# A change to a kernel

A Trainium2 kernel in raw Bass. Each change is traced through the code before it is run; then its result is given, and at the end why.

## The inputs

The reference program's inputs, by name, type and shape:

~~~text
L0_attn_x: float32 [8, 1024, 512]
L0_attn_time_decay: float32 [512]
L0_attn_time_first: float32 [512]
L0_attn_time_mix_k: float32 [1, 1, 512]
L0_attn_time_mix_v: float32 [1, 1, 512]
L0_attn_time_mix_r: float32 [1, 1, 512]
L0_attn_Wk: float32 [512, 512]
L0_attn_Wv: float32 [512, 512]
L0_attn_Wr: float32 [512, 512]
L0_attn_Wo: float32 [512, 512]
L0_ffn_scores: float32 [2048, 8]
L0_ffn_expert_weights: float32 [2048, 2]
L0_ffn_top_experts: int32 [2048, 2]
L0_ffn_w1: float32 [512, 4096]
L0_ffn_w2: float32 [4096, 512]
L0_c: float32 [8, 512]
L0_wmod: float32 [512, 3072]
~~~

## The kernel

This version passes the check below. Parts that the changes do not touch are left out, as marked.

~~~python
# ... lines 1 to 3 stand in the diff
P = 128
F32 = mybir.dt.float32
F32R = mybir.dt.float32r
ALU = mybir.AluOpType
ACT = mybir.ActivationFunctionType
EPS = 1e-5
# ... lines 10 to 15 stand in the diff
TT_ = ST // P
STEPS = B * T // ST
NTOK = 2048
FT = 4
FH = 4096
GROUPS = FH // (FT * P)
CHUNKS = NTOK // ST
TOKT = NTOK // P
MK, MV, MR, MO = range(4)
SPLIT = 2
SCALE1, SHIFT1, SCALE2, SHIFT2 = range(4)
def attention(nc, io, per, scratch, out):
    with ExitStack() as ctx:
        def sb(name, shape, dt=F32):
            return ctx.enter_context(nc.sbuf_tensor(name, shape, dt))
        def sem(name):
            return ctx.enter_context(nc.semaphore(name))
        xin = sb("xin", [P, 2, TT_, C])
        xres = sb("xres", [P, TT_, C])
        gate = sb("gate", [P, C])
        bn6 = sb("bn6", [P, TT_, 6])
        mv = sb("mv", [P, TT_, 2])
        lnv = sb("lnv", [P, TT_])
        rstd = sb("rstd", [P, TT_])
        nmr = sb("nmr", [P, TT_])
        mod = sb("mod", [P, 2, CT])
        hT = sb("hT", [P, CT, ST + 1])
        mix_hi = sb("mix_hi", [P, SPLIT, CT, ST], F32R)
        mix_lo = sb("mix_lo", [P, SPLIT, CT, ST], F32R)
        whole = sb("whole", [P, 2, CT, ST])
        mix = [whole[:, 0], whole[:, 1], whole[:, 1]]
        state = sb("state", [P, 2, 3, 2, ST + 1])
        k_bufs = sb("k_bufs", [P, 2, 2, ST])
# ... lines 49 to 60 stand in the diff
        c_in = gate[0:B, :]
        chan_rows = state_bufs[0:5 * CT, 0, 0, 0:P]
        w_raw = [t[:].rearrange("p a b c -> p (a b) c") for t in (k_bufs, vb, r_bufs)] + [wo_ga[:]]
        wmod1 = whole[:].rearrange("p m c t -> p (m c t)").rearrange("p (k n) -> p k n", k=CT)
        wmod_ga = yT[:, 1]
        wmod_gb = xres
        mod_rows = ha[0:B, 0:2, :]
        gate_rows, gate_abs = wo_ga[0:B, 0:2, :], wo_ga[0:B, 2:4, :]
        pair1 = state[:, 1].rearrange("p a i t -> p (a i t)")
        silu_exp, silu_den, silu_rec = (
            pair1[:, i * CT * B:(i + 1) * CT * B].rearrange("p (c b) -> p c b", c=CT) for i in range(3))
        siluT = per["siluT"]
        chan_ps = misc[:, 0, 0:5 * CT]
        cT_ps = misc[:, 1, 0:CT * B].rearrange("p (k b) -> p k b", k=CT)
        wmod2 = xin[:].rearrange("p h t c -> p (h t) c").rearrange("p (k q) c -> p k q c", k=CT)
        mod2_rows = whole[0:B, 0, 0:2, :]
        mod2_ps = proj[1][:, 1, 0:2 * CT * B].rearrange("p (q c b) -> p q c b", q=2, c=CT)
        mod1_ps = proj[1][:, 0, 0:2 * CT * B].rearrange("p (q c b) -> p q c b", q=2, c=CT)
        c_loaded = sem("c_loaded")
        chan_loaded = sem("chan_loaded")
# ... lines 81 to 86 left out
        eps_ready = sem("eps_ready")
        chan_in_psum = sem("chan_in_psum")
        chan_ready = sem("chan_ready")
        const_ready = sem("const_ready")
# ... lines 91 to 110 left out
        wt_even = sem("wt_even")
        wt_odd = sem("wt_odd")
        x_loaded = [sem("x_loaded0"), sem("x_loaded1")]
        xres_loaded = sem("xres_loaded")
        gate_loaded = sem("gate_loaded")
        out_stored = sem("out_stored")
        mod_ready = sem("mod_ready")
        bn_ready = sem("bn_ready")
        mv_ready = sem("mv_ready")
        lnv_ready = sem("lnv_ready")
        rstd_ready = sem("rstd_ready")
        nmr_ready = sem("nmr_ready")
        xn_ready = sem("xn_ready")
        xnT_in_psum = sem("xnT_in_psum")
        shift_ready = sem("shift_ready")
        hT_ready = sem("hT_ready")
        mixprod_ready = sem("mixprod_ready")
        mixsum_ready = sem("mixsum_ready")
        mixhi_ready = sem("mixhi_ready")
        mixlo_ready = sem("mixlo_ready")
# ... lines 131 to 159 stand in the diff
        o_in_psum = sem("o_in_psum")
        wo_ready = sem("wo_ready")
        res_ready = sem("res_ready")
        x_rows = io["x"].rearrange("(s t p) c -> s p t c", t=TT_, p=P)
        out_rows = out.rearrange("(s t p) c -> s p t c", t=TT_, p=P)
        block = ctx.enter_context(nc.Block())
        def over_batches(eng, batch):
            batch(0, first=True, last=False)
            with eng.Fori(1, B - 1) as b:
                batch(b, first=False, last=False)
            batch(B - 1, first=False, last=True)
        @block.sync
        def _(sp):
            def load_x(b, h):
                s = b * 2 + h
                sp.dma_start(xin[:, h], x_rows[bass.ds(s, 1)].rearrange("o p t c -> (o p) t c")
                             ).then_inc(x_loaded[h], 16)
            def load_gate(b):
                sp.dma_start(gate[:], scratch["gates"][0, bass.ds(b, 1), :].to_broadcast([P, C])
                             ).then_inc(gate_loaded, 16)
# ... lines 180 to 215 left out
                        load_x(b + 1 + h, 1 - h)
                    if left == 0 and h == 0:
                        sp.wait_ge(xnT_in_psum, STEPS * 4)
                        sp.dma_start(wmod2.rearrange("p k q c -> p k (q c)"), wmod_rows[:, :, 3 * C:5 * C]
                                     ).then_inc(wmod2_loaded, 16)
                    if not (first and h == 0):
                        residual(s - 1, not first)
            batch(0, True, 2)
            with sp.Fori(1, B - 2) as b:
                batch(b, False, 2)
            batch(B - 2, False, 1)
            batch(B - 1, False, 0)
            step = STEPS - 1
            sp.wait_ge(out_stored, step * 16)
            sp.dma_start(xres[:], x_rows[step]).then_inc(xres_loaded, 16)
            for t in range(TT_):
                sp.wait_ge(res_ready, step * 4 + t + 1)
                sp.dma_start(out_rows[step, :, t], xres[:, t]).then_inc(out_stored, 16)
            sp.wait_ge(out_stored, (step + TT_) * 16)
        @block.gpsimd
# ... lines 236 to 241 stand in the diff
        @block.scalar
        def _(act):
            def transposed_weights(m):
                for c in range(0, CT, 1 if m < SPLIT else 2):
                    act.wait_ge(wt_in_psum, 4 * m + c + 1)
                    if m < SPLIT:
                        nc.scalar.activation(per["wT_hi"][:, m, c, :], proj[2][:, c % 2], ACT.Copy
                                             ).then_inc(wt_hi_ready, 1)
                    else:
                        nc.scalar.activation(per["wT"][:, m - SPLIT, c, :], proj[2][:, 0], ACT.Copy
                                             ).then_inc(wt_even, 1)
            def rstd_of(s):
                act.wait_ge(mv_ready, s * 4 + 4)
                nc.scalar.activation(lnv[:], mv[:, :, 1], ACT.Ln, bias=per["eps"][:, 0:1]).then_inc(lnv_ready, 1)
                act.wait_ge(lnv_ready, s + 1)
                nc.scalar.activation(rstd[:], lnv[:], ACT.Exp, scale=-0.5).then_inc(rstd_ready, 1)
            def normalise(s, h):
                act.wait_ge(nmr_ready, s + 1)
                for t in range(TT_):
                    nc.scalar.activation(xin[:, h, t], xin[:, h, t], ACT.Identity, bias=nmr[:, t:t + 1],
                                         scale=rstd[:, t:t + 1]).then_inc(xn_ready, 1)
            def modulate(s, b, cs, first_step):
# ... lines 264 to 267 left out
                for c in cs:
                    act.wait_ge(xnT_in_psum, s * 4 + c + 1)
                    nc.scalar.activation(hT[:, c, 1:ST + 1], misc[:, c % 2], ACT.Identity,
                                         bias=mod[:, SHIFT1, c:c + 1], scale=mod[:, SCALE1, c:c + 1]
                                         ).then_inc(hT_ready, 1)
            def mixprods(s, m, cs, old):
                if m == 0 and old:
                    act.wait_ge(mixlo_ready, s * 2 * SPLIT - 2)
                if m == 1 and old:
                    act.wait_ge(in_psum[2], s * 2)
                if m == 2:
                    act.wait_ge(mixlo_ready, s * 2 * SPLIT + 4)
                for c in cs:
                    if m == 0:
                        act.wait_ge(hT_ready, s * 4 + c + 1)
                    nc.scalar.activation(mix[m][:, c], hT[:, c, 1:ST + 1], ACT.Copy,
                                         scale=per["chan"][:, m, c:c + 1]).then_inc(mixprod_ready, 1)
            def mix_leading(s, m, old):
                if old:
                    act.wait_ge(in_psum[m], s * 2)
                for k in range(0, CT, 2):
                    act.wait_ge(mixsum_ready, s * 12 + 4 * m + k + 2)
                    nc.scalar.activation(mix_hi[:, m, k:k + 2], mix[m][:, k:k + 2], ACT.Copy).then_inc(mixhi_ready, 1)
            def evacuate_kv(u, q, m, old):
                act.wait_ge(in_psum[m], u + 1)
                if old and m == 0:
                    act.wait_ge(kp_ready, u)
                if old and m == 1:
                    act.wait_ge(y_ready, u - 1)
                nc.scalar.activation(kb if m == 0 else vb[:, q], proj[m][:], ACT.Copy
                                     ).then_inc(k_ready if m == 0 else v_ready, 1)
# ... lines 299 to 309 stand in the diff
                    c = 2 * p + i
                    nc.scalar.activation(e1[:, i], kp[:, i], ACT.Relu, bias=per["neg_w"][:, c:c + 1]
                                         ).then_inc(e1_arg, 1)
                    nc.scalar.activation(ha[:, i], kp[:, i], ACT.Relu, bias=per["w"][:, c:c + 1], scale=-1.0
                                         ).then_inc(ha_arg, 1)
                act.wait_ge(e1_arg, u * 2 + 2)
# ... lines 316 to 347 stand in the diff
            normalise(0, 0)
            act.wait_ge(mod_rows_in_psum, 1)
            nc.scalar.activation(mod_rows[:, 0], proj[1][0:B, 0], ACT.Copy).then_inc(mod_rows_ready, 1)
            modulate(0, 0, range(CT), True)
            mixprods(0, 0, range(CT), False)
            transposed_weights(2)
            mix_leading(0, 0, False)
            mixprods(0, 1, range(CT), False)
            transposed_weights(3)
            mix_leading(0, 1, False)
            mixprods(0, 2, range(CT), False)
            rstd_of(1)
            evacuate_kv(0, 0, 0, False)
# ... lines 361 to 367 stand in the diff
                    u = b * 4 + 2 * h
                    ahead = not (last and h == 1)
                    nb = b + h
                    behind = not (first and h == 0)
                    if ahead:
                        modulate(s + 1, nb, range(0, 2), False)
                    evacuate_r(u, behind)
                    if ahead:
                        mixprods(s + 1, 0, range(0, 2), True)
                    log_den(u)
                    evacuate_kv(u + 1, 1, 0, True)
                    if ahead:
                        modulate(s + 1, nb, range(2, 4), False)
                    inverse(u)
                    if ahead:
                        mixprods(s + 1, 0, range(2, 4), True)
                    state_weights(u + 1, 1)
                    if ahead:
                        mix_leading(s + 1, 0, True)
# ... lines 387 to 393 stand in the diff
                        rstd_of(s + 2)
                    evacuate_r(u + 1, True)
                    if ahead:
                        evacuate_kv(u + 2, 0, 0, True)
                        mixprods(s + 1, 2, range(CT), True)
                    log_den(u + 1)
                    if not last:
                        normalise(s + 2, h)
                    inverse(u + 1)
# ... lines 403 to 409 stand in the diff
                nc.scalar.activation(mod2_rows[:, q], proj[0][0:B, q], ACT.Copy).then_inc(mod2_rows_ready, 1)
        @block.tensor
        def _(pe):
            def transposes(s, h, cs, old):
                pe.wait_ge(xn_ready, s * 4 + 4)
                for c in cs:
                    if c >= 2:
                        pe.wait_ge(hT_ready, s * 4 + c - 1)
                    elif old:
                        pe.wait_ge(res_ready, s * 4 - 9 + c)
                    for t in range(TT_):
                        last = nc.tensor.transpose(misc[:, c % 2, t * P:(t + 1) * P], xin[:, h, t, c * P:(c + 1) * P],
                                                   per["ident"][:])
                    last.then_inc(xnT_in_psum, 1)
            def project(s, h, p, u, ms, old):
                for m in ms:
                    if m < SPLIT:
                        pe.wait_ge(mixlo_ready, s * 2 * SPLIT + 2 * m + 2)
# ... lines 428 to 434 stand in the diff
                            if m < SPLIT:
                                hi, lo = (per[w][:, m, c, d * P:(d + 1) * P] for w in ("wT_hi", "wT_lo"))
                                nc.tensor.matmul(proj[m][:, i], hi, mix_hi[:, m, c], start=(c == 0), stop=False)
                                nc.tensor.matmul(proj[m][:, i], hi, mix_lo[:, m, c], start=False, stop=False)
                                last = nc.tensor.matmul(proj[m][:, i], lo, mix_hi[:, m, c], start=False,
                                                        stop=(c == CT - 1))
                            else:
                                last = nc.tensor.matmul(proj[m][:, i], per["wT"][:, m - SPLIT, c, d * P:(d + 1) * P],
                                                        mix[m][:, c], start=(c == 0), stop=(c == CT - 1))
                    last.then_inc(in_psum[m], 1)
            def out_project(s, b, h, ts, ahead):
                pe.wait_ge(wo_ready, b * 4 + 4)
                pe.wait_ge(y_ready, s * 2 + 2)
                for t in ts:
                    if t >= 2:
                        pe.wait_ge(res_ready, s * 4 + t - 1)
                    elif ahead:
                        pe.wait_ge(hT_ready, s * 4 + 8 + t + 3)
                    else:
                        pe.wait_ge(res_ready, s * 4 - 1 + t)
                    for c in range(CT):
                        last = nc.tensor.matmul(misc[:, t % 2], yT[:, h, c, t * P:(t + 1) * P], wo_ga[:, c],
                                                start=(c == 0), stop=(c == CT - 1))
                    last.then_inc(o_in_psum, 1)
            def transpose_weights(m):
                pe.wait_ge(w_loaded[m], 16)
                for c in range(CT):
# ... lines 462 to 466 left out
                    for t in range(CT):
                        last = nc.tensor.transpose(proj[2][:, c % 2, t * P:(t + 1) * P],
# ... lines 469 to 492 left out
            modulation(proj[1][0:B, SCALE1], wmod1, 1).then_inc(mod_rows_in_psum, 1)
            modulation(proj[1][0:B, SHIFT1], wmod1, 0).then_inc(mod_rows_in_psum, 1)
# ... lines 495 to 540 left out
            pe.wait_ge(k_ready, STEPS * 2)
            for q in range(2):
                for k in range(CT):
                    last = nc.tensor.matmul(proj[0][0:B, q], siluT[:, k, :], wmod2[:, k, 1 - q], start=(k == 0),
                                            stop=(k == CT - 1))
                last.then_inc(mod2_rows_in_psum, 1)
            pe.wait_ge(v_ready, STEPS * 2)
# ... lines 548 to 555 left out
        def _(dve):
            def stats(s, h, x_count, ts, old):
                if old:
# ... lines 559 to 565 left out
            def neg_mean_rstd(s, old):
                if old:
# ... lines 568 to 570 left out
                nc.vector.scalar_tensor_tensor(out=nmr[:], in0=mv[:, :, 0], scalar=-1.0, in1=rstd[:],
                                               op0=ALU.mult, op1=ALU.mult).then_inc(nmr_ready, 1)
            def shift(s, h, first_step):
# ... lines 574 to 577 left out
                else:
                    dve.wait_ge(hT_ready, s * 4)
                    nc.vector.tensor_copy(hT[:, :, 0], hT[:, :, ST]).then_inc(shift_ready, 1)
# ... lines 581 to 585 left out
            def add_shifted(s, m, cs):
                for c in cs:
# ... lines 588 to 590 left out
                    nc.vector.scalar_tensor_tensor(out=mix[m][:, c], in0=hT[:, c, 0:ST],
                                                   scalar=per["one_less_mix"][:, m, c:c + 1], in1=mix[m][:, c],
                                                   op0=ALU.mult, op1=ALU.add).then_inc(mixsum_ready, 1)
# ... lines 594 to 598 left out
            def state_start(u, p, h):
                st = state[:, p]
                if h == 0:
                    nc.vector.memset(st[:, 0, :, 0], NEG_HUGE).then_inc(init_ready, 1)
                    nc.vector.memset(st[:, 1:3, :, 0], 0.0).then_inc(init_ready, 1)
                else:
                    nc.vector.tensor_copy(st[:, 0, :, 0], st[:, 0, :, ST]).then_inc(init_ready, 1)
                    nc.vector.tensor_copy(st[:, 1:3, :, 0], st[:, 1:3, :, ST]).then_inc(init_ready, 1)
            def running_max(u, p):
                st = state[:, p]
                dve.wait_ge(k_ready, u + 1)
                dve.wait_ge(init_ready, u * 2 + 2)
                for i in range(2):
                    c = 2 * p + i
                    nc.vector.tensor_tensor_scan(st[:, 0, i, 1:ST + 1], per["w"][:, c:c + 1].to_broadcast([P, ST]),
                                                 kb[:, i], st[:, 0, i, 0:1], ALU.add, ALU.max
                                                 ).then_inc(max_ready, 1)
                dve.wait_ge(max_ready, u * 2 + 2)
                nc.vector.tensor_tensor(kp[:], kb[:], st[:, 0, :, 0:ST], ALU.subtract).then_inc(kp_ready, 1)
            def denominator_states(u, p):
                st = state[:, p]
                dve.wait_ge(ha_ready, u + 1)
                dve.wait_ge(e1_ready, u + 1)
                for i in range(2):
                    nc.vector.tensor_tensor_scan(st[:, 2, i, 1:ST + 1], e1[:, i], ha[:, i], st[:, 2, i, 0:1],
                                                 ALU.mult, ALU.add).then_inc(den_state, 1)
            def weighted_values(u, q):
                dve.wait_ge(v_ready, u + 1)
                dve.wait_ge(den_state, u * 2 + 2)
                nc.vector.tensor_tensor(ha[:], ha[:], vb[:, q], ALU.mult).then_inc(e2v_ready, 1)
            def numerator_states(u, p):
                st = state[:, p]
                dve.wait_ge(e2v_ready, u + 1)
# ... lines 632 to 667 stand in the diff
                for c in range(CT):
                    nc.vector.tensor_tensor(wo_ga[:, c], per["wT"][:, MO - SPLIT, c], gate[:], ALU.mult
                                            ).then_inc(wo_ready, 1)
            def residual(step, ts):
                for t in ts:
                    dve.wait_ge(o_in_psum, step * 4 + t + 1)
                    dve.wait_ge(xres_loaded, step * 16 + 16)
                    nc.vector.tensor_tensor(xres[:, t], misc[:, t % 2], xres[:, t], ALU.add).then_inc(res_ready, 1)
            def transposed_weights(m):
                if m < SPLIT:
                    for c in range(CT):
                        dve.wait_ge(wt_hi_ready, 4 * m + c + 1)
                        nc.vector.tensor_tensor(per["wT_lo"][:, m, c, :], proj[2][:, c % 2], per["wT_hi"][:, m, c, :],
                                                ALU.subtract).then_inc(wt_lo_ready, 1)
                else:
                    for c in range(1, CT, 2):
                        dve.wait_ge(wt_in_psum, 4 * m + c + 1)
                        nc.vector.tensor_copy(per["wT"][:, m - SPLIT, c, :], proj[2][:, 1]).then_inc(wt_odd, 1)
            def modulation_rows(ps, first_row, done):
                for q in range(2):
                    nc.vector.tensor_scalar(per["modT"][:, :, first_row + q, :].rearrange("p b c -> p c b"), ps[:, q],
                                            1.0 - q, None, ALU.add).then_inc(done, 1)
            dve.wait_ge(chan_in_psum, 1)
            nc.vector.tensor_copy(per["chan"][:].rearrange("p i c -> p (i c)"), chan_ps).then_inc(chan_ready, 1)
            dve.wait_ge(c_exp_ready, 1)
            nc.vector.tensor_scalar(silu_den[:], silu_exp[:], 1.0, None, ALU.add).then_inc(silu_step, 1)
            dve.wait_ge(silu_step, 1)
            nc.vector.reciprocal(silu_rec[:], silu_den[:]).then_inc(silu_step, 1)
            dve.wait_ge(silu_step, 2)
            nc.vector.tensor_tensor(siluT[:], cT_ps, silu_rec[:], ALU.mult).then_inc(silu_step, 1)
# ... lines 698 to 705 stand in the diff
            transposed_weights(1)
            stats(0, 0, 16, range(TT_), False)
            dve.wait_ge(bn_ready, 4)
            shift(0, 0, True)
            aggregate()
            neg_mean_rstd(0, False)
            dve.wait_ge(mod_rows_in_psum, 2)
            nc.vector.tensor_copy(mod_rows[:, 1], proj[1][0:B, 1]).then_inc(mod_rows_ready, 1)
            dve.wait_ge(mod1_in_psum, 1)
# ... lines 715 to 721 stand in the diff
            add_shifted(0, 1, range(CT))
            transposed_weights(3)
            mix_rest(0, 1, (0, 2))
            stats(1, 1, 16, range(TT_), True)
            dve.wait_ge(bn_ready, 8)
            add_shifted(0, 2, range(CT))
            aggregate()
            neg_mean_rstd(1, True)
            state_start(0, 0, 0)
            running_max(0, 0)
            def gates():
                dve.wait_ge(gates_in_psum, 1)
                nc.vector.tensor_scalar(gate_rows, misc[0:B], 0.0, 2.0, ALU.is_ge, ALU.mult).then_inc(gates_taken, 1)
                nc.vector.tensor_scalar(gate_abs, misc[0:B], -1.0, None, ALU.mult).then_inc(gates_taken, 1)
                dve.wait_ge(gates_taken, 2)
                nc.vector.scalar_tensor_tensor(out=gate_abs, in0=gate_abs, scalar=GATE_FLOOR, in1=misc[0:B],
                                               op0=ALU.max, op1=ALU.max).then_inc(gates_taken, 1)
                dve.wait_ge(gates_taken, 3)
                nc.vector.scalar_tensor_tensor(out=gate_rows, in0=gate_rows, scalar=1.0, in1=gate_abs,
                                               op0=ALU.subtract, op1=ALU.mult).then_inc(gate_rows_ready, 1)
            def batch(b, first, last):
                for h in range(2):
                    s = b * 2 + h
                    u = b * 4 + 2 * h
                    ahead = not (last and h == 1)
                    behind = not (first and h == 0)
                    if ahead:
                        if h == 1:
                            batch_mod(b + 1, True)
                        shift(s + 1, 1 - h, False)
                    if not last:
                        stats(s + 2, h, b * 16 + 32, range(0, 3), True)
                    denominator_states(u, 0)
# ... lines 755 to 766 stand in the diff
                    if ahead:
                        add_shifted(s + 1, 0, range(0, 2))
                    output(u, 0, 0, h, s, not first)
                    if ahead:
                        add_shifted(s + 1, 0, range(2, 4))
                    if not last:
                        dve.wait_ge(bn_ready, s * 4 + 12)
                    denominator_states(u + 1, 1)
                    if not last:
                        aggregate()
                    if ahead:
                        mix_rest(s + 1, 0, (0,))
                    weighted_values(u + 1, 1)
                    if ahead:
                        mix_rest(s + 1, 0, (2,))
                    numerator_states(u + 1, 1)
                    if ahead:
                        add_shifted(s + 1, 1, range(CT))
                    if behind:
                        residual(s - 1, range(0, 2))
                    if ahead:
# ... lines 788 to 804 stand in the diff
                    if behind:
                        residual(s - 1, range(2, 4))
                    else:
                        gates()
            over_batches(dve, batch)
            dve.wait_ge(mod2_in_psum, 1)
            modulation_rows(mod2_ps, SCALE2, mod2_ready)
            residual(STEPS - 1, range(TT_))
def ffn(nc, io, per, out):
    with ExitStack() as ctx:
        def sb(name, shape, dt=F32):
            return ctx.enter_context(nc.sbuf_tensor(name, shape, dt))
        def sem(name):
            return ctx.enter_context(nc.semaphore(name))
        xT_hi = sb("xT_hi", [P, CT, NTOK], F32R)
        xT_lo = sb("xT_lo", [P, CT, NTOK], F32R)
        w1_hi = sb("w1_hi", [P, 2, CT, FT * P], F32R)
        w1_lo = sb("w1_lo", [P, 2, CT, FT * P], F32R)
        w2_hi = sb("w2_hi", [P, 2, FT, C], F32R)
        w2_lo = sb("w2_lo", [P, 2, FT, C], F32R)
        wraw = sb("ffn_wraw", [P, CT, C])
        y = sb("y", [P, TOKT, C])
        h_raw = sb("h_raw", [P, 2, ST])
        h_hi = sb("h_hi", [P, 2, FT, ST], F32R)
        h_lo = sb("h_lo", [P, 2, FT, ST], F32R)
# ... lines 830 to 838 left out
        up = ctx.enter_context(nc.psum_tensor("up", [P, FT, ST], F32))
# ... lines 840 to 865 left out
        y_ready = sem("ffn_y_ready")
# ... lines 867 to 883 left out
        def _(sp):
# ... lines 885 to 903 left out
            for b in range(2):
                sp.dma_start(gate[:, b], per["gates"][1, b:b + 1, :].to_broadcast([P, C])).then_inc(gates_loaded, 16)
# ... lines 906 to 913 left out
        def _(act):
# ... lines 915 to 929 left out
            def chunk_rstd(c):
                ts = slice(4 * c, 4 * c + 4)
                act.wait_ge(mv_ready, 4 * c + 4)
                nc.scalar.activation(lnv[:, ts], mv[:, ts, 1], ACT.Ln, bias=per["eps"][:, 0:1]).then_inc(lnv_ready, 1)
                act.wait_ge(lnv_ready, c + 1)
                nc.scalar.activation(rstd[:, ts], lnv[:, ts], ACT.Exp, scale=-0.5).then_inc(rstd_ready, 1)
            def chunk_normalise(c):
                act.wait_ge(nmr_ready, c + 1)
                for t in range(4 * c, 4 * c + 4):
                    nc.scalar.activation(y[:, t], y[:, t], ACT.Identity, bias=nmr[:, t:t + 1], scale=rstd[:, t:t + 1]
                                         ).then_inc(xn_ready, 1)
            def chunk_modulate(c):
                for k in range(CT):
# ... lines 943 to 948 left out
                    nc.scalar.activation(h_raw[:, k % 2], down[:, k], ACT.Identity,
                                         bias=per["modT"][:, b, SHIFT2, k:k + 1],
                                         scale=per["modT"][:, b, SCALE2, k:k + 1]).then_inc(xT_ready, 1)
                    act.wait_ge(xT_ready, 4 * c + k + 1)
                    nc.scalar.activation(xT_hi[:, k, c * ST:(c + 1) * ST], h_raw[:, k % 2], ACT.Copy
# ... lines 954 to 986 left out
        def _(pe):
            def first_product(job, g, q, chunk, fs, prologue, group0):
                pe.wait_ge(wlo_ready[0], g * 2 + 2)
                for f in fs:
                    if not prologue:
                        pe.wait_ge(gelu_ready, job * 4 - 3 + f)
                    ft, ts = slice(f * P, (f + 1) * P), slice(chunk * ST, (chunk + 1) * ST)
# ... lines 994 to 1001 left out
            def second_product(job, g, q, hq, old):
                pe.wait_ge(hlo_ready, job * 4 + 4)
                pe.wait_ge(wlo_ready[1], g * 2 + 2)
                for t in range(TT_):
                    if old:
                        pe.wait_ge(y_ready, job * 4 - 3 + t)
# ... lines 1008 to 1047 left out
        def _(dve):
# ... lines 1049 to 1061 left out
            def accumulate(job, chunk, old):
                for t in range(TT_):
                    n = chunk * TT_ + t
                    dve.wait_ge(y_in_psum, job * 4 + t + 1)
                    if old:
                        dve.wait_ge(y_ready, job * 4 - 4 * CHUNKS + t + 1)
                    nc.vector.tensor_tensor(y[:, n], down[:, t], y[:, n], ALU.add).then_inc(y_ready, 1)
# ... lines 1069 to 1075 left out
            def chunk_neg_mean_rstd(c):
# ... lines 1077 to 1079 left out
                nc.vector.scalar_tensor_tensor(out=nmr[:, ts], in0=mv[:, ts, 0], scalar=-1.0, in1=rstd[:, ts],
                                               op0=ALU.mult, op1=ALU.mult).then_inc(nmr_ready, 1)
            def chunk_normalise(c):
                dve.wait_ge(nmr_ready, c + 1)
                for t in range(4 * c, 4 * c + 4):
                    nc.vector.tensor_scalar(y[:, t], y[:, t], rstd[:, t:t + 1], nmr[:, t:t + 1], ALU.mult, ALU.add
                                            ).then_inc(xn_late_ready, 1)
            def chunk_rest(c):
                for k in range(CT):
                    dve.wait_ge(xhi_ready, 4 * c + k + 1)
                    cs = slice(c * ST, (c + 1) * ST)
# ... lines 1091 to 1110 left out
            nc.vector.tensor_tensor(wsum[:], ew[:, :, 0], ew[:, :, 1], ALU.add).then_inc(wsum_ready, 1)
            dve.wait_ge(zero_ready, CHUNKS)
            def finish(chunk):
# ... lines 1114 to 1116 left out
                for n in range(4 * chunk, 4 * chunk + 4):
                    dve.wait_ge(y_ready, (GROUPS - 1) * CHUNKS * 4 + n + 1)
                    nc.vector.scalar_tensor_tensor(out=y[:, n], in0=y[:, n], scalar=wsum[:, n:n + 1],
                                                   in1=gate[:, n // (T // P)], op0=ALU.mult, op1=ALU.mult
                                                   ).then_inc(scaled_ready, 1)
                    dve.wait_ge(scaled_ready, n + 1)
                    dve.wait_ge(x1_loaded[chunk % 2], chunk // 2 * 16 + 16)
                    nc.vector.tensor_tensor(y[:, n], y[:, n], x1[:, chunk % 2, n % TT_], ALU.add
                                            ).then_inc(sum_ready, 1)
            def turn(it, first, last):
                for j in range(JOBS):
                    job = it * JOBS + j
                    if not (last and j == JOBS - 1):
                        h_rest(job + 1, (j + 1) % 2, not (first and j == 0))
                    accumulate(job, j % CHUNKS, not (first and j < CHUNKS))
                    if last and j >= CHUNKS:
                        finish(j - CHUNKS)
                    if j % CHUNKS in (1, 2) and not (last and j > CHUNKS):
                        split_rest(it * 2 + j // CHUNKS + 1, (j // CHUNKS + 1) % 2, j % CHUNKS - 1)
            over_turns(dve, turn)
def adaln_rwkv_ffn(nc, io, out):
    with ExitStack() as ctx:
        def sb(name, shape, dt=F32):
            return ctx.enter_context(nc.sbuf_tensor(name, shape, dt))
        scratch = {"gates": nc.dram_tensor("gates", (2, B, C), F32, kind="Internal").ap()}
# ... lines 1142 to 1152 stand in the diff
        }
        with ExitStack() as attention_only:
            for name, count, dt in (("wT", 4 - SPLIT, F32), ("wT_hi", SPLIT, F32R), ("wT_lo", SPLIT, F32R)):
                per[name] = attention_only.enter_context(nc.sbuf_tensor(name, [P, count, CT, C], dt))
            attention(nc, io, per, scratch, out)
        ffn(nc, io, per, out)
_INS = {
    "L0_attn_x": "x", "L0_attn_time_decay": "decay", "L0_attn_time_first": "first", "L0_attn_time_mix_k": "mix_k",
    "L0_attn_time_mix_v": "mix_v", "L0_attn_time_mix_r": "mix_r", "L0_attn_Wk": "Wk", "L0_attn_Wv": "Wv",
    "L0_attn_Wr": "Wr", "L0_attn_Wo": "Wo", "L0_ffn_expert_weights": "ew", "L0_ffn_w1": "w1", "L0_ffn_w2": "w2",
    "L0_c": "c", "L0_wmod": "wmod",
}
def kernel(**inputs):
    import numpy as _np
    import concourse.bacc as _bacc
    from concourse import mybir as _mybir
    from concourse.bass_utils import run_bass_kernel_spmd as _run
    nc = _bacc.Bacc("TRN2", target_bir_lowering=False, num_devices=1, dynamic_dma_scratch_size=1024)
    arrays, io = {}, {}
    for name, short in _INS.items():
# ... lines 1173 to 1183 left out
~~~

## The check

Each version is built for the chip and then run in the instruction-level simulator with its race detector on. The run must end, and the outputs must be finite and agree with the reference within bounds. A version can fail by a data race, a semaphore race, a deadlock, NaN or inf, wrong values, a read of memory that it has not written, or a refusal by the build. The simulator fills memory that was never written with NaN and refuses most reads of bytes that still belong to an earlier tile. The race detector takes semaphore waits and drains, with what follows from them, as order. Queue order serves between TensorE's matmuls and transposes, except in the row-tile case below; on another engine it does not order a compute instruction's write after an earlier compute instruction's read, whatever the distance. It also counts as data races, when nothing orders them, two engines on one PSUM bank and 32-partition quadrant, reads included; two matmuls from different row tiles of one tiling mode into one bank and quadrant; and two Pool instructions in which different Q7 cores both read or both write the same 16 partitions, the cores being counted from each operand's start partition. A wait on an engine's compute instruction covers its earlier compute instructions. Most reads of SBUF or PSUM bytes last written under another tensor's name are refused, padding included.

## Change 1, to the kernel above

~~~diff
--- before.py
+++ after.py
@@ -1,3 +1,4 @@
+import math
 from contextlib import ExitStack
 import concourse.bass as bass
 from concourse import mybir
@@ -10,6 +11,9 @@
 LN_EXP_SET = 6
 NEG_HUGE = -1e38
 GATE_FLOOR = 0.25
+OUT_CAP = 2.0 ** 34
+R_FLOOR = -29.0
+LOG_SCALE = 2.0 ** -20
 B, T, C = 8, 1024, 512
 CT = C // P
 ST = 512
@@ -49,12 +53,11 @@
         kb, kp = k_bufs[:, 0], k_bufs[:, 1]
         vb = sb("vb", [P, 2, 2, ST])
         r_bufs = sb("r_bufs", [P, 2, 2, ST])
-        mb, eb = r_bufs[:, 0], r_bufs[:, 1]
+        er = r_bufs[:, 0]
         wo_ga = sb("wo_ga", [P, CT, C])
         state_bufs = sb("state_bufs", [P, 2, 2, ST])
         e1, ha = state_bufs[:, 0], state_bufs[:, 1]
-        out_weights = sb("out_weights", [P, 2, 2, ST])
-        ga, gb = out_weights[:, 0], out_weights[:, 1]
+        gw = sb("out_weight", [P, 2, ST])
         yT = sb("yT", [P, 2, CT, ST])
         proj = [ctx.enter_context(nc.psum_tensor(f"proj{m}", [P, 2, ST], F32)) for m in range(3)]
         misc = ctx.enter_context(nc.psum_tensor("misc", [P, 2, ST], F32))
@@ -131,29 +134,23 @@
         in_psum = [sem("k_in_psum"), sem("v_in_psum"), sem("r_in_psum")]
         k_ready = sem("k_ready")
         v_ready = sem("v_ready")
-        m_ready = sem("m_ready")
-        absr_ready = sem("absr_ready")
-        eb_ready = sem("eb_ready")
+        r_taken = sem("r_taken")
+        er_ready = sem("er_ready")
         init_ready = sem("init_ready")
         max_ready = sem("max_ready")
         kp_ready = sem("kp_ready")
         e1_arg = sem("e1_arg")
         ha_arg = sem("ha_arg")
-        ga_arg = sem("ga_arg")
-        gb_arg = sem("gb_arg")
         e1_ready = sem("e1_ready")
         ha_ready = sem("ha_ready")
-        ga_ready = sem("ga_ready")
-        gb_ready = sem("gb_ready")
+        gw_ready = sem("gw_ready")
         den_state = sem("den_state")
         e2v_ready = sem("e2v_ready")
         num_state = sem("num_state")
         n2_ready = sem("n2_ready")
-        state_out = sem("state_out")
         den_ready = sem("den_ready")
         full_den_ready = sem("full_den_ready")
         log_ready = sem("log_ready")
-        logm_ready = sem("logm_ready")
         inv_ready = sem("inv_ready")
         num_ready = sem("num_ready")
         y_ready = sem("y_ready")
@@ -236,6 +233,8 @@
         def _(pool):
             pool.memset(per["ident"][:], 0.0).then_inc(ident_zero, 1)
             pool.memset(per["eps"][:], EPS).then_inc(eps_ready, 1)
+            pool.memset(per["r_floor"][:], -R_FLOOR).then_inc(eps_ready, 1)
+            pool.memset(per["log_shift"][:], math.log(LOG_SCALE)).then_inc(eps_ready, 1)
             pool.wait_ge(ident_zero, 1)
             pool.affine_select(out=per["ident"][:], in_=per["ident"][:], compare_op=ALU.not_equal, fill=1.0, base=0,
                                pattern=[[-1, P]], channel_multiplier=1).then_inc(ident_ready, 1)
@@ -299,11 +298,10 @@
             def evacuate_r(u, old):
                 act.wait_ge(in_psum[2], u + 1)
                 if old:
-                    act.wait_ge(logm_ready, u)
-                nc.scalar.activation(mb, proj[2][:], ACT.Relu, scale=-1.0).then_inc(m_ready, 1)
-                nc.scalar.activation(eb, proj[2][:], ACT.Abs).then_inc(absr_ready, 1)
-                act.wait_ge(absr_ready, u + 1)
-                nc.scalar.activation(eb, eb, ACT.Exp, scale=-1.0).then_inc(eb_ready, 1)
+                    act.wait_ge(full_den_ready, u)
+                nc.scalar.activation(er, proj[2][:], ACT.Relu, bias=per["r_floor"][:, 0:1]).then_inc(r_taken, 1)
+                act.wait_ge(r_taken, u + 1)
+                nc.scalar.activation(er, er, ACT.Exp, bias=per["r_floor"][:, 0:1], scale=-1.0).then_inc(er_ready, 1)
             def state_weights(u, p):
                 act.wait_ge(kp_ready, u + 1)
                 for i in range(2):
@@ -316,32 +314,27 @@
                 nc.scalar.activation(e1[:], e1[:], ACT.Exp, scale=-1.0).then_inc(e1_ready, 1)
                 act.wait_ge(ha_arg, u * 2 + 2)
                 nc.scalar.activation(ha[:], ha[:], ACT.Exp, scale=-1.0).then_inc(ha_ready, 1)
-            def output_weights(u, p, old):
+            def output_weight(u, p, old):
                 if old:
                     act.wait_ge(y_ready, u)
                 for i in range(2):
                     c = 2 * p + i
-                    nc.scalar.activation(ga[:, i], kp[:, i], ACT.Relu, bias=per["neg_u"][:, c:c + 1], scale=-1.0
-                                         ).then_inc(ga_arg, 1)
-                    nc.scalar.activation(gb[:, i], kp[:, i], ACT.Relu, bias=per["chan"][:, 4, c:c + 1]
-                                         ).then_inc(gb_arg, 1)
-                act.wait_ge(ga_arg, u * 2 + 2)
-                nc.scalar.activation(ga[:], ga[:], ACT.Exp, scale=-1.0).then_inc(ga_ready, 1)
-                act.wait_ge(gb_arg, u * 2 + 2)
-                nc.scalar.activation(gb[:], gb[:], ACT.Exp, scale=-1.0).then_inc(gb_ready, 1)
+                    nc.scalar.activation(gw[:, i], kp[:, i], ACT.Exp, bias=per["chan"][:, 4, c:c + 1]
+                                         ).then_inc(gw_ready, 1)
             def log_den(u):
                 act.wait_ge(full_den_ready, u + 1)
-                nc.scalar.activation(ga[:], ga[:], ACT.Ln).then_inc(log_ready, 1)
+                nc.scalar.activation(gw[:], gw[:], ACT.Ln, scale=LOG_SCALE).then_inc(log_ready, 1)
             def inverse(u):
-                act.wait_ge(logm_ready, u + 1)
-                nc.scalar.activation(ga[:], ga[:], ACT.Exp, scale=-1.0).then_inc(inv_ready, 1)
+                act.wait_ge(log_ready, u + 1)
+                nc.scalar.activation(gw[:], gw[:], ACT.Exp, bias=per["log_shift"][:, 0:1], scale=-1.0
+                                     ).then_inc(inv_ready, 1)
             act.add_instruction(mybir.InstLoadActFuncSet(name=nc.get_next_instruction_name(),
                                                          act_func_set_id=LN_EXP_SET, ins=[], outs=[]))
             act.wait_ge(cT_in_psum, 1)
             nc.scalar.activation(silu_exp[:], cT_ps, ACT.Exp, scale=-1.0).then_inc(c_exp_ready, 1)
             act.wait_ge(chan_ready, 1)
             nc.scalar.activation(per["neg_w"][:], per["chan"][:, 3, :], ACT.Exp).then_inc(decay_ready, 1)
-            act.wait_ge(eps_ready, 1)
+            act.wait_ge(eps_ready, 3)
             transposed_weights(0)
             transposed_weights(1)
             rstd_of(0)
@@ -361,7 +354,7 @@
             normalise(1, 1)
             state_weights(0, 0)
             evacuate_kv(0, 0, 1, False)
-            output_weights(0, 0, False)
+            output_weight(0, 0, False)
             def batch(b, first, last):
                 for h in range(2):
                     s = b * 2 + h
@@ -387,7 +380,7 @@
                     evacuate_kv(u + 1, 1, 1, behind)
                     if ahead:
                         mixprods(s + 1, 1, range(CT), True)
-                    output_weights(u + 1, 1, True)
+                    output_weight(u + 1, 1, True)
                     if ahead:
                         mix_leading(s + 1, 1, True)
                     if not last:
@@ -403,7 +396,7 @@
                     if ahead:
                         state_weights(u + 2, 0)
                         evacuate_kv(u + 2, 0, 1, True)
-                        output_weights(u + 2, 0, True)
+                        output_weight(u + 2, 0, True)
             over_batches(act, batch)
             for q in range(2):
                 act.wait_ge(mod2_rows_in_psum, q + 1)
@@ -428,7 +421,7 @@
                     else:
                         pe.wait_ge(mixsum_ready, s * 12 + 4 * m + 4)
                     if old:
-                        pe.wait_ge((k_ready, v_ready, absr_ready)[m], u)
+                        pe.wait_ge((k_ready, v_ready, r_taken)[m], u)
                     for i in range(2):
                         d = 2 * p + i
                         for c in range(CT):
@@ -632,36 +625,30 @@
                 for i in range(2):
                     nc.vector.tensor_tensor_scan(st[:, 1, i, 1:ST + 1], e1[:, i], ha[:, i], st[:, 1, i, 0:1],
                                                  ALU.mult, ALU.add).then_inc(num_state, 1)
-            def outputs(u, p, q):
-                st = state[:, p]
+            def weighted_output(u, q):
                 dve.wait_ge(e2v_ready, u + 1)
-                dve.wait_ge(ga_ready, u + 1)
-                nc.vector.tensor_tensor(vb[:, q], ga[:], vb[:, q], ALU.mult).then_inc(n2_ready, 1)
-                dve.wait_ge(gb_ready, u + 1)
+                dve.wait_ge(gw_ready, u * 2 + 2)
+                nc.vector.scalar_tensor_tensor(out=vb[:, q], in0=gw[:], scalar=OUT_CAP, in1=vb[:, q], op0=ALU.min,
+                                               op1=ALU.mult).then_inc(n2_ready, 1)
+            def denominator(u, p):
+                dve.wait_ge(n2_ready, u + 1)
+                nc.vector.scalar_tensor_tensor(out=gw[:], in0=gw[:], scalar=OUT_CAP, in1=state[:, p, 2, :, 0:ST],
+                                               op0=ALU.min, op1=ALU.add).then_inc(den_ready, 1)
+            def full_denominator(u):
+                dve.wait_ge(er_ready, u + 1)
+                dve.wait_ge(den_ready, u + 1)
+                nc.vector.scalar_tensor_tensor(out=gw[:], in0=er, scalar=1.0, in1=gw[:], op0=ALU.add,
+                                               op1=ALU.mult).then_inc(full_den_ready, 1)
+            def numerator(u, p, q):
+                dve.wait_ge(n2_ready, u + 1)
                 dve.wait_ge(num_state, u * 2 + 2)
-                state_part = gb.rearrange("p (o i) t -> p o i t", o=1).to_broadcast([P, 2, 2, ST])
-                nc.vector.tensor_tensor(state_bufs[:], state_part, st[:, 1:3, :, 0:ST], ALU.mult
-                                        ).then_inc(state_out, 1)
-            def denominator(u):
-                dve.wait_ge(state_out, u + 1)
-                nc.vector.tensor_tensor(ga[:], ga[:], ha[:], ALU.add).then_inc(den_ready, 1)
-            def full_denominator(u, q):
-                dve.wait_ge(eb_ready, u + 1)
-                dve.wait_ge(den_ready, u + 1)
-                nc.vector.scalar_tensor_tensor(out=ga[:], in0=eb, scalar=1.0, in1=ga[:], op0=ALU.add,
-                                               op1=ALU.mult).then_inc(full_den_ready, 1)
-                dve.wait_ge(n2_ready, u + 1)
-                nc.vector.tensor_tensor(vb[:, q], vb[:, q], e1[:], ALU.add).then_inc(num_ready, 1)
-            def log_plus_m(u):
-                dve.wait_ge(log_ready, u + 1)
-                dve.wait_ge(m_ready, u + 1)
-                nc.vector.tensor_tensor(ga[:], ga[:], mb, ALU.add).then_inc(logm_ready, 1)
+                nc.vector.tensor_tensor(vb[:, q], vb[:, q], state[:, p, 1, :, 0:ST], ALU.add).then_inc(num_ready, 1)
             def output(u, p, q, h, s, wait_free):
                 if wait_free:
                     dve.wait_ge(o_in_psum, s * 4 - 4)
                 dve.wait_ge(num_ready, u + 1)
                 dve.wait_ge(inv_ready, u + 1)
-                nc.vector.tensor_tensor(yT[:, h, 2 * p:2 * p + 2], vb[:, q], ga[:], ALU.mult).then_inc(y_ready, 1)
+                nc.vector.tensor_tensor(yT[:, h, 2 * p:2 * p + 2], vb[:, q], gw[:], ALU.mult).then_inc(y_ready, 1)
             def gate_projection(b):
                 dve.wait_ge(o_in_psum, b * 8)
                 dve.wait_ge(gate_loaded, b * 16 + 16)
@@ -698,8 +685,6 @@
             dve.wait_ge(chan_ready, 1)
             nc.vector.tensor_scalar(per["one_less_mix"][:], per["chan"][:, 0:3, :], -1.0, 1.0, ALU.mult, ALU.add
                                     ).then_inc(const_ready, 1)
-            nc.vector.tensor_scalar(per["neg_u"][:], per["chan"][:, 4, :], -1.0, None, ALU.mult
-                                    ).then_inc(const_ready, 1)
             dve.wait_ge(decay_ready, 1)
             nc.vector.tensor_scalar(per["w"][:], per["neg_w"][:], -1.0, None, ALU.mult).then_inc(const_ready, 1)
             transposed_weights(0)
@@ -715,7 +700,7 @@
             modulation_rows(mod1_ps, SCALE1, mod1_ready)
             dve.wait_ge(mod1_ready, 2)
             batch_mod(0, False)
-            dve.wait_ge(const_ready, 3)
+            dve.wait_ge(const_ready, 2)
             add_shifted(0, 0, range(CT))
             transposed_weights(2)
             mix_rest(0, 0, (0, 2))
@@ -755,12 +740,12 @@
                     weighted_values(u, 0)
                     if not last:
                         stats(s + 2, h, b * 16 + 32, range(3, TT_), True)
+                    weighted_output(u, 0)
+                    denominator(u, 0)
                     numerator_states(u, 0)
-                    outputs(u, 0, 0)
+                    full_denominator(u)
                     state_start(u + 1, 1, h)
-                    denominator(u)
-                    full_denominator(u, 0)
-                    log_plus_m(u)
+                    numerator(u, 0, 0)
                     running_max(u + 1, 1)
                     if h == 1:
                         gate_projection(b)
@@ -788,17 +773,17 @@
                         mix_rest(s + 1, 1, (0, 2))
                     if not last:
                         neg_mean_rstd(s + 2, True)
-                    outputs(u + 1, 1, 1)
+                    weighted_output(u + 1, 1)
                     if ahead:
                         state_start(u + 2, 0, 1 - h)
                         add_shifted(s + 1, 2, range(0, 1))
-                    denominator(u + 1)
+                    denominator(u + 1, 1)
                     if ahead:
                         add_shifted(s + 1, 2, range(1, 2))
-                    full_denominator(u + 1, 1)
+                    full_denominator(u + 1)
                     if ahead:
                         add_shifted(s + 1, 2, range(2, 4))
-                    log_plus_m(u + 1)
+                    numerator(u + 1, 1, 1)
                     if ahead:
                         running_max(u + 2, 0)
                     output(u + 1, 1, 1, h, s, not first)
@@ -1142,11 +1127,12 @@
         per = {
             "ident": sb("ident", [P, P]),
             "eps": sb("eps", [P, 1]),
+            "r_floor": sb("r_floor", [P, 1]),
+            "log_shift": sb("log_shift", [P, 1]),
             "chan": sb("chan", [P, 5, CT]),
             "one_less_mix": sb("one_less_mix", [P, 3, CT]),
             "neg_w": sb("neg_w", [P, CT]),
             "w": sb("w", [P, CT]),
-            "neg_u": sb("neg_u", [P, CT]),
             "modT": sb("modT", [P, B, 4, CT]),
             "siluT": sb("siluT", [P, CT, B]),
             "gates": scratch["gates"],
~~~

### Trace

1. Hunks, in order.
   - Constants `OUT_CAP`, `R_FLOOR`, `LOG_SCALE` and `import math` are added.
   - `mb, eb` become `er = r_bufs[:, 0]`. The two-slot `out_weights` (8 KiB per partition) becomes `gw` (4 KiB).
   - Semaphores `m_ready`, `absr_ready`, `eb_ready`, the `ga`/`gb` set, `state_out` and `logm_ready` go. `r_taken`, `er_ready` and `gw_ready` come.
   - Pool writes `r_floor` and `log_shift`, raising `eps_ready` to 3.
   - ACT: `evacuate_r`, `output_weight`, `log_den` and `inverse` are rewritten.
   - PE: the wait before refilling `proj[2]` uses `r_taken`.
   - DVE: `outputs` and `log_plus_m` are replaced by `weighted_output`, `denominator`, `full_denominator` and `numerator`. `neg_u` goes and the `const_ready` wait drops to 2.
   - Call sites are reordered, and `per` gains two [P, 1] tiles and loses `neg_u`.

2. Constants. Are the new tiles written before they are read? `pool.memset(per["r_floor"][:], -R_FLOOR)` writes 29 and the other writes ln(2^-20). Each adds one to `eps_ready`, giving 3 with `eps`. ACT runs `act.wait_ge(eps_ready, 3)` in its prologue, before the first `evacuate_r`. On `const_ready`, one_less_mix and w give exactly 2, and the DVE waits for 2. No printed line reads `neg_u` any more, and no other printed wait is on `const_ready`. The left-out lines are not judged.

3. Algebra of r. Relu(r + 29) is max(r, -29) + 29. Exp with scale -1 and bias 29 then gives exp(-max(r, -29)), at most about 2^41.8. `full_denominator` forms (er + 1) * gw, which is the sigmoid denominator times the state denominator. The result is right and finite.

4. Algebra of the log. The largest product is about 2^34 * 2^42 = 2^76. `scale=LOG_SCALE` brings it to about 2^56 before Ln. `inverse` computes exp(-(ln x - 20 ln 2) - 20 ln 2) = 1/x, near 2^-76 at the smallest, which fp32 holds. The small end is also safe: after the first token the state denominator is about 1 or more, and at the first token gw is capped at 2^34.

5. Output formula. The old ratio used exp(min(z, 0)) and exp(-max(z, 0)) with z = kp + u. Dividing both parts by the second factor gives (e^z v + num) / (e^z + den), which the new lines build. A cap at 2^34 changes the ratio by about 2^-34. Values agree.

6. First token of a batch. `nc.vector.memset(st[:, 0, :, 0], NEG_HUGE)` puts -1e38 there, so `kp` in column 0 is about 1e38. The new line `nc.scalar.activation(gw[:, i], kp[:, i], ACT.Exp, bias=per["chan"][:, 4, c:c + 1]` then takes Exp of 1e38, which is inf in fp32. The old code passed Relu and a scale of -1 first, so it stayed in [0, 1]. Who reads this inf? `weighted_output` takes `scalar=OUT_CAP ... op0=ALU.min`, giving 2^34 before the multiply. `denominator` takes the same min before the add and overwrites gw. No inf * 0 and no inf - inf is formed. The inf lives in gw only between Exp and `denominator`, and no output receives it. The stated condition is on the outputs, but a simulator that objects to any non-finite intermediate would stop here. That is the open point.

7. `gw` ordering, u = 0, 1 and general. ACT writes two halves, so `gw_ready` is 2u + 2 after unit u, and `weighted_output` waits for that. `denominator` waits for `n2_ready` u + 1, so its in-place write follows the earlier read. `full_denominator` waits for `den_ready`, `log_den` for `full_den_ready`, `inverse` for `log_ready`, and `output` for `inv_ready`. The next `output_weight` waits for `y_ready` u, counting all earlier units' outputs. Closed by that wait.

8. `er` and `proj[2]`. `evacuate_r(u)` waits for `full_den_ready` u, the last reader of the previous `er`. Its Exp waits for `r_taken` u + 1. PE waits for `r_taken` u before overwriting the bank, and only the Relu reads the bank now.

9. `kp` against the next `running_max`. ACT reads `kp` in `state_weights` and `output_weight`. DVE's `weighted_output(u, 0)` waits for `gw_ready`, covering earlier ACT reads, before `running_max(u + 1, 1)`. In the second half `weighted_output(u + 1, 1)` likewise precedes `running_max(u + 2, 0)`.

10. `state` is now read directly. `denominator` reads row 2; its scans were awaited through `den_state` in `weighted_values`. `numerator` reads row 1 after `num_state` 2u + 2. Could `state_start(u + 2, 0, ...)` overwrite column 0 while these reads run? DVE queue order does not count. But `full_denominator(u)` waits for `den_ready` and `output(u, ...)` waits for `num_ready` u + 1, both earlier in DVE's stream. For pair 1, `output(u + 1, ...)` waits before the next trip's `state_start`. The copies from column ST follow the `num_state` wait of the same pair's previous unit. The row 0 read that made `kp` is covered through ACT and `e1_ready`.

11. `e1` and `ha` are no longer overwritten by the removed product. The next `state_weights` waits for a `kp_ready` of a `running_max` issued after `numerator_states`, so their last DVE reads are covered. For `vb`, `weighted_output` waits for `e2v_ready`, `numerator` for `n2_ready` and `output` for `num_ready`.

12. Deadlock, middle trip. ACT does evacuate_r(u), log_den(u), the k evacuation of u + 1, then inverse(u). DVE reaches full_denominator(u) with only `er_ready` of this trip's ACT signals, which precedes log_den, then numerator(u) with its own semaphores, and `running_max(u + 1, 1)` with `k_ready`, which ACT issues after log_den. In the second half, `add_shifted(s + 1, 2, ...)` needs mixprods issued after `evacuate_r(u + 1)`, whose wait `full_den_ready` u + 1 is already met. At the last h nothing ahead is required. No cycle appears.

13. Legality. The min, add and mult forms of `scalar_tensor_tensor` take SBUF fp32 with matching [P, 2, ST] shapes. Bias operands are [P, 1]. SBUF use falls in `attention`.

14. Weighing. Ordering, counts and values all close. The riskiest new access is the Exp of about 1e38, whose inf is consumed through `op0=ALU.min` in both readers, so finite outputs are expected. The remaining danger is an objection to inf on the way; a pass is the likelier forecast, by a moderate margin.

Verdict before the run: it passes the check (chance of passing: 60 in 100).

### Result

The version produced NaN or inf.

~~~text
NonfiniteError: dt.float32@k_bufs_set+1024:[[2048, 128], [1, 512]]_acted has 255 nonfinite elements, 0.38909912109375%
~~~

## Why change 1 failed

Another version passed the same check. Against the failing version (the hunks that bear on the fault; 4 others are left out):

~~~diff
--- before.py
+++ after.py
@@ -11,7 +11,7 @@
 LN_EXP_SET = 6
 NEG_HUGE = -1e38
 GATE_FLOOR = 0.25
-OUT_CAP = 2.0 ** 34
+LOG_CAP = 34 * math.log(2.0)
 R_FLOOR = -29.0
 LOG_SCALE = 2.0 ** -20
 B, T, C = 8, 1024, 512
@@ -235,6 +236,7 @@
             pool.memset(per["eps"][:], EPS).then_inc(eps_ready, 1)
             pool.memset(per["r_floor"][:], -R_FLOOR).then_inc(eps_ready, 1)
             pool.memset(per["log_shift"][:], math.log(LOG_SCALE)).then_inc(eps_ready, 1)
+            pool.memset(per["log_cap"][:], LOG_CAP).then_inc(eps_ready, 1)
             pool.wait_ge(ident_zero, 1)
             pool.affine_select(out=per["ident"][:], in_=per["ident"][:], compare_op=ALU.not_equal, fill=1.0, base=0,
                                pattern=[[-1, P]], channel_multiplier=1).then_inc(ident_ready, 1)
@@ -319,8 +321,11 @@
                     act.wait_ge(y_ready, u)
                 for i in range(2):
                     c = 2 * p + i
-                    nc.scalar.activation(gw[:, i], kp[:, i], ACT.Exp, bias=per["chan"][:, 4, c:c + 1]
-                                         ).then_inc(gw_ready, 1)
+                    nc.scalar.activation(gw[:, i], kp[:, i], ACT.Relu, bias=per["cap_less_u"][:, c:c + 1], scale=-1.0
+                                         ).then_inc(gw_arg, 1)
+                act.wait_ge(gw_arg, u * 2 + 2)
+                nc.scalar.activation(gw[:], gw[:], ACT.Exp, bias=per["log_cap"][:, 0:1], scale=-1.0
+                                     ).then_inc(gw_ready, 1)
             def log_den(u):
                 act.wait_ge(full_den_ready, u + 1)
                 nc.scalar.activation(gw[:], gw[:], ACT.Ln, scale=LOG_SCALE).then_inc(log_ready, 1)
@@ -627,13 +632,11 @@
                                                  ALU.mult, ALU.add).then_inc(num_state, 1)
             def weighted_output(u, q):
                 dve.wait_ge(e2v_ready, u + 1)
-                dve.wait_ge(gw_ready, u * 2 + 2)
-                nc.vector.scalar_tensor_tensor(out=vb[:, q], in0=gw[:], scalar=OUT_CAP, in1=vb[:, q], op0=ALU.min,
-                                               op1=ALU.mult).then_inc(n2_ready, 1)
+                dve.wait_ge(gw_ready, u + 1)
+                nc.vector.tensor_tensor(vb[:, q], gw[:], vb[:, q], ALU.mult).then_inc(n2_ready, 1)
             def denominator(u, p):
                 dve.wait_ge(n2_ready, u + 1)
-                nc.vector.scalar_tensor_tensor(out=gw[:], in0=gw[:], scalar=OUT_CAP, in1=state[:, p, 2, :, 0:ST],
-                                               op0=ALU.min, op1=ALU.add).then_inc(den_ready, 1)
+                nc.vector.tensor_tensor(gw[:], gw[:], state[:, p, 2, :, 0:ST], ALU.add).then_inc(den_ready, 1)
             def full_denominator(u):
                 dve.wait_ge(er_ready, u + 1)
                 dve.wait_ge(den_ready, u + 1)
@@ -685,6 +688,8 @@
             dve.wait_ge(chan_ready, 1)
             nc.vector.tensor_scalar(per["one_less_mix"][:], per["chan"][:, 0:3, :], -1.0, 1.0, ALU.mult, ALU.add
                                     ).then_inc(const_ready, 1)
+            nc.vector.tensor_scalar(per["cap_less_u"][:], per["chan"][:, 4, :], -1.0, LOG_CAP, ALU.mult, ALU.add
+                                    ).then_inc(const_ready, 1)
             dve.wait_ge(decay_ready, 1)
             nc.vector.tensor_scalar(per["w"][:], per["neg_w"][:], -1.0, None, ALU.mult).then_inc(const_ready, 1)
             transposed_weights(0)
~~~

The message names `k_bufs` at offset 1024 in a row of 2048: `kp[:, 0]`, 128 by 512 elements. `_acted` points to an activation reading it, the new `ACT.Exp, bias=per["chan"][:, 4, c:c + 1]`, since the other activations of `kp` printed are Relus and the version that passed turns this one into a Relu as well.

At each batch start `state_start` writes `NEG_HUGE`, so `kp = kb - (-1e38)` is about 1e38 in column 0. Exp overflows fp32, in 128 elements of such a block. The message counts 255, so 127 more overflow elsewhere, where `kp` plus the bias passes about 88.7; their places are not printed.

The deciding rule is the message's own: an activation result may not be non-finite, even on the way. The cap `op0=ALU.min` comes only afterwards, on the Vector engine.

The repair caps the exponent. `Relu(cap_less_u - kp)` is 0 for huge `kp`, and `ACT.Exp, bias=per["log_cap"][:, 0:1], scale=-1.0` then gives 2^34. The overflow is cured at its source, and the two `min`s become needless.

By the code's arithmetic, a chip that returns inf gets 2^34 from both `min`s and correct outputs, so likely only the checker objects. Not run.

The trace in hindsight. Step 6 found the overflow and excused it: "no output receives it". It took the finite-output condition as the whole test, although the check also lists "NaN or inf" as a failure of its own, apart from "wrong values" and not limited to outputs. With that wording, a certain inf at the first `output_weight` should have turned the forecast to a failure. Step 14 called the same inf "the remaining danger" yet still ranked a pass above it.

Step 6 also looked at column 0 alone. That accounts for 128 elements, while the message has 255. A plain Exp of `kp` plus u overflows wherever the sum passes about 88.7, and the `OUT_CAP` line itself shows that large exponents were expected. Step 6 was right that the passing code was protected: `ga` used Relu with scale -1 and `gb` used Relu, each followed by `ACT.Exp, scale=-1.0`, so neither could exceed 1.

Step 5's error of about 2^-34 is too small, since the state denominator can sum many terms; the error grows with that sum but stays slight. No second fault was named.

To carry over. When a change replaces a Relu-guarded Exp with a bare Exp that is capped afterwards, put the sentinel (here `NEG_HUGE`) through the Exp itself; a `min` in a later instruction does not help under a check that refuses non-finite values on the way.
